# A change to a kernel

A Trainium2 kernel in Tile. Each change is traced through the code before it is run; then its result is given, and at the end why.

## The inputs

From the reference program:

~~~python
kernel_name = 'mk_metaformer_d4_conv_nhwc96_8481a1'
~~~

The reference program's inputs, by name, type and shape:

~~~text
x: float32 [4, 64, 64, 96]
L0_conv_ln_gamma: float32 [96]
L0_conv_ln_beta: float32 [96]
L0_conv_W_in: float32 [96, 4896]
L0_conv_b_in: float32 [4896]
L0_conv_W_out: float32 [96, 96]
L0_conv_b_out: float32 [96]
L0_ffn_W1: float32 [384, 96]
L0_ffn_b1: float32 [384]
L0_ffn_W2: float32 [96, 384]
L0_ffn_b2: float32 [96]
L1_conv_in_proj_w: float32 [384, 96]
L1_conv_conv_w: float32 [192, 1, 3, 3]
L1_conv_conv_b: float32 [192]
L1_conv_x_proj_weight: float32 [4, 38, 192]
L1_conv_dt_projs_weight: float32 [4, 192, 6]
L1_conv_dt_projs_bias: float32 [4, 192]
L1_conv_A_logs: float32 [768, 16]
L1_conv_Ds: float32 [768]
L1_conv_out_norm_w: float32 [192]
L1_conv_out_norm_b: float32 [192]
L1_conv_out_proj_w: float32 [96, 192]
L1_ffn_W1: float32 [384, 96]
L1_ffn_b1: float32 [384]
L1_ffn_W2: float32 [96, 384]
L1_ffn_b2: float32 [96]
L2_conv_in_proj_w: float32 [384, 96]
L2_conv_conv_w: float32 [192, 1, 3, 3]
L2_conv_conv_b: float32 [192]
L2_conv_x_proj_weight: float32 [4, 38, 192]
L2_conv_dt_projs_weight: float32 [4, 192, 6]
L2_conv_dt_projs_bias: float32 [4, 192]
L2_conv_A_logs: float32 [768, 16]
L2_conv_Ds: float32 [768]
L2_conv_out_norm_w: float32 [192]
L2_conv_out_norm_b: float32 [192]
L2_conv_out_proj_w: float32 [96, 192]
L2_ffn_W1: float32 [384, 96]
L2_ffn_b1: float32 [384]
L2_ffn_W2: float32 [96, 384]
L2_ffn_b2: float32 [96]
L3_conv_in_proj_w: float32 [384, 96]
L3_conv_conv_w: float32 [192, 1, 3, 3]
L3_conv_conv_b: float32 [192]
L3_conv_x_proj_w: float32 [4, 38, 192]
L3_conv_dt_w: float32 [4, 192, 6]
L3_conv_dt_b: float32 [4, 192]
L3_conv_A_logs: float32 [768, 16]
L3_conv_Ds: float32 [768]
L3_conv_ln_g: float32 [192]
L3_conv_ln_b: float32 [192]
L3_conv_out_proj_w: float32 [96, 192]
L3_ffn_W1: float32 [384, 96]
L3_ffn_b1: float32 [384]
L3_ffn_W2: float32 [96, 384]
L3_ffn_b2: float32 [96]
~~~

## The kernel

This version passes the check below. Parts that the changes do not touch are left out, as marked.

~~~python
from contextlib import ExitStack
import numpy as np
import concourse.bass as bass
import concourse.tile as tile
from concourse import mybir
from concourse._compat import with_exitstack
from concourse.masks import make_identity
F32 = mybir.dt.float32
F16 = mybir.dt.float16
BF16 = mybir.dt.bfloat16
F8 = mybir.dt.float8e5
AF = mybir.ActivationFunctionType
ALU = mybir.AluOpType
NB = 4
HW = 64
L = HW * HW
C = 96
NS = 16
DI = 192
R = 6
HID = 4 * C
T = 1024
MM = 512
G = MM // 128
NSTRIP = L // MM
SR = MM // HW
NSEG = L // T
PAD = HW + 2
CHUNKS = (((0, 0), (64, 1)), ((64, 0), (0, 1)), ((128, 0), (128, 1)))
NB3 = 96
NC2 = 2 * NS
XPW = NB3 + 2 * R
W_IN = 0
W_OUT = W_IN + 6 * 128
W_CW = W_OUT + 2 * C
W_CB = W_CW + 9 + 6
W_DTB = W_CB + 2
W_AL = W_DTB + 6
W_DS = W_AL + 6 * NS
W_LN = W_DS + 6
W_XP = W_LN + 4
W_SSM = W_XP + 6 * XPW
LG, LQ = C // 32, NS // 4
LT = LG * LQ
# ... lines 45 to 52 left out
F_N = F_B2 + C
class InOrder:
    def __init__(self, tc, engine):
        self.tc, self.engine, self.last = tc, engine, None
    def __getattr__(self, name):
        f = getattr(self.engine, name)
        def call(*a, **k):
            ins = f(*a, **k).ins
            if self.last is not None:
                self.tc.add_manual_dep(
                    ins,
                    self.last,
                    mybir.DependencyInfo(mybir.DependencyClass.NoSync, mybir.DependencyReason.DATA),
                    reason="in order",
                )
            self.last = ins.name
        return call
class Chain:
    def __init__(self, gen, need=False):
        self.gen, self.need, self.done = gen, need, False
@with_exitstack
def metaformer(ctx: ExitStack, tc: tile.TileContext, x, l0_ab, l0_rest, ssm, ffn, out):
    nc = tc.nc
    pe, act, dve, pool, sp = (
        InOrder(tc, e) for e in (nc.tensor, nc.scalar, nc.vector, nc.gpsimd, nc.sync)
    )
    pools = {
        n: ctx.enter_context(tc.tile_pool(name=f"sb{n}", bufs=n)) for n in (1, 2, 3, 4, 5, 6, 13)
    }
    dram = ctx.enter_context(tc.tile_pool(name="dram", bufs=6, space=bass.MemoryType.DRAM))
    pbc = ctx.enter_context(tc.tile_pool(name="pbc", bufs=2, space=bass.MemoryType.PSUM))
    def sb(bufs, tag, shape, dtype=F32):
        return pools[bufs].tile(shape, dtype, tag=tag, name=tag)
    def const(name, shape, dtype=F32):
        return pools[1].tile(shape, dtype, name=name)
    wides = []
    def wide():
        return wides[0].tile([128, T], F32, tag="bc", name="bc")
    banks = {"free": 2, "back": 0, "pool": pbc}
    def bank(name):
        banks["free"] -= 1
        return banks["pool"].tile([128, MM], F32, tag="ps", name=name)
    def release():
        banks["back"] += 1
    def settle():
        banks["free"] += banks["back"]
        banks["back"] = 0
    def pump(chain):
        if chain is None or chain.done:
            return False
        if callable(chain.need):
            if not chain.need():
                return False
        elif chain.need and banks["free"] < 1:
            return False
        try:
            chain.need = next(chain.gen)
        except StopIteration:
            chain.done = True
        return True
    def drain(chain, others=lambda: None, until=lambda: False):
        while chain is not None and not chain.done and not until():
            if not pump(chain):
                others()
            settle()
    ident = const("ident", [128, 128])
    make_identity(nc, ident)
    twice = const("twice", [128, 128])
    for k in range(2):
        p = slice(64 * k, 64 * k + 64)
        dve.tensor_copy(twice[p, 0:64], ident[p, p])
        dve.tensor_copy(twice[p, 64:128], ident[p, p])
    stacked = twice[:, 0:64]
    mod32 = sb(3, "h", [NB3, 32])
    dve.tensor_tensor(mod32, ident[0:NB3, 0:32], ident[0:NB3, 32:64], ALU.add)
    dve.tensor_tensor(mod32, mod32, ident[0:NB3, 64:96], ALU.add)
    sel = const("sel", [NB3, NS, 128], BF16)
    for n in range(NS):
        for k in range(2):
            at = NS * k + n
            dve.tensor_copy(
                sel[:, n, 64 * k : 64 * k + 64], mod32[:, at : at + 1].to_broadcast([NB3, 64])
            )
    fold = const("fold", [128, 32])
    dve.tensor_tensor(fold, ident[:, 0:32], ident[:, 32:64], ALU.add)
    dve.tensor_tensor(fold, fold, ident[:, 64:96], ALU.add)
    dve.tensor_tensor(fold, fold, ident[:, 96:128], ALU.add)
    ones = const("ones", [128, 1])
    pool.memset(ones, 1.0)
    minus = const("minus", [128, 1])
    pool.memset(minus, -1.0)
    small = {}
    for i, e in enumerate((1e-5, 1e-6)):
        small[e] = const(f"small{i}", [128, 1])
        pool.memset(small[e], e)
    ffw = []
    for layer in range(4):
# ... lines 150 to 160 left out
    class Norm:
        def __init__(self):
            t = sb(13, "norm", [128, 3, G])
            self.v, self.r, self.nm = (t[:, i, :] for i in range(3))
            self.known = False
        def measure(self, src, width, e):
            st = sb(5, "st", [128, G, 6])
            mv = sb(5, "mv", [128, G, 2])
            for g in range(G):
                dve.bn_stats(st[:, g, :], src[:, g, 0:width])
                if g % 2:
                    yield
# ... lines 173 to 175 left out
            act.activation(self.v, mv[:, :, 1], AF.Identity, bias=small[e])
            act.activation(self.nm, mv[:, :, 0], AF.Copy, scale=-1.0)
            pending.append(self)
        def settle(self):
            act.activation(self.r, self.r, AF.Exp, scale=-0.5)
            yield
            refine(self.r, self.v)
            pool.tensor_tensor(self.nm, self.nm, self.r, ALU.mult)
    pending = []
    def logarithms():
        for n in pending:
            act.activation(n.r, n.v, AF.Ln)
            n.known = True
        pending.clear()
    def refine(r, v):
        t = sb(5, "t", [128, G])
        pool.tensor_tensor(t, r, r, ALU.mult)
        pool.tensor_tensor(t, t, v, ALU.mult)
        pool.tensor_scalar(t, t, -0.5, 1.5, ALU.mult, ALU.add)
        pool.tensor_tensor(r, r, t, ALU.mult)
    def normalise(dst, src, width, r, nm):
        for g in range(G):
            act.activation(
                dst[:, g, 0:width],
                src[:, g, 0:width],
                AF.Identity,
                bias=nm[:, g : g + 1],
                scale=r[:, g : g + 1],
            )
    def transpose_strip(ps, src, lo, hi):
        for g in range(G):
            pe.transpose(ps[0 : hi - lo, 128 * g : 128 * g + 128], src[:, g, lo:hi], ident)
    def tokens(d, s):
        return d[s * MM : (s + 1) * MM, :].rearrange("(g p) c -> p g c", p=128)
    class Weights:
        def __init__(self, layer):
            self.layer, self.xp = layer, None
            self.w = sb(2, "w", [128, W_XP])
            sp.dma_start(out=self.w, in_=ssm[layer - 1, :, 0:W_XP])
        def derive(self):
            w = self.w
            self.decay = sb(2, "decay", [128, 6 * NS])
            act.activation(self.decay, w[:, W_AL:W_DS], AF.Exp)
            dve.tensor_scalar(self.decay, self.decay, -1.0, None, ALU.mult)
            skip = sb(2, "skip", [128, 3])
            dve.tensor_tensor(skip, w[:, W_DS : W_DS + 3], w[:, W_DS + 3 : W_DS + 6], ALU.add)
            self.skip = sb(2, "skipd", [128, 3, 64])
            for c in range(3):
                dve.tensor_scalar(self.skip[:, c, :], stacked, skip[:, c : c + 1], None, ALU.mult)
        def load_xp(self):
            if self.xp is None:
                self.xp = sb(1, "xp", [128, 6 * XPW])
                sp.dma_start(out=self.xp, in_=ssm[self.layer - 1, :, W_XP:W_SSM])
        def derive_taps(self, some):
            if 0 in some:
                self.lo = sb(1, "tap_lo", [128, 9, 128])
                self.hi = sb(1, "tap_hi", [128, 6, 128])
            for t in some:
                src, dst = (ident, self.lo[:, t, :]) if t < 9 else (twice, self.hi[:, t - 9, :])
                act.activation(dst, src, AF.Copy, scale=self.w[:, W_CW + t : W_CW + t + 1])
    weights = {}
    class Image:
        pass
    def join_orders(im, s, hold):
        yr, yc = hold["in"].pop(s)
        if s + 1 < NSTRIP:
            load_y(im, s + 1, hold)
        cols_a, part_c = hold["cols"]
        yt = sb(2, "yt", [128, G, DI])
        def join(ps, g):
            t0, r0 = 128 * g, SR * s + 2 * g
            o, hi = ps[:, g % 2, 0:128], ps[:, g % 2, 128:DI]
            pe.matmul(o, yr[:, t0 : t0 + 128], ident, start=True, stop=False)
            for r in range(2):
                v = cols_a.rearrange("p (c r) -> p r c", r=HW)[:, r0 + r, :]
                pe.matmul(o[64 * r : 64 * r + 64], v, ident, start=False, stop=True)
            yield
            pe.matmul(hi, yc[:, t0 : t0 + 128], ident[0:64, 0:64], start=True, stop=False)
            for r in range(2):
                for k in range(2):
                    p = slice(64 * k, 64 * k + 64)
                    v = part_c.rearrange("p (c r) -> p r c", r=HW)[p, r0 + r, :]
                    q = 64 * r + 32 * k
                    pe.matmul(
                        hi[q : q + 32], v, ident[p, p], start=False, stop=True, tile_position=(64 * k, q)
                    )
        for pair in range(2):
            ps = bank("y_t")[:, 0 : 2 * DI].rearrange("p (g c) -> p g c", g=2)
            yield from join(ps, 2 * pair)
            yield
            yield from join(ps, 2 * pair + 1)
            yield
            act.copy(yt[:, 2 * pair : 2 * pair + 2, :], ps)
            release()
            yield pair == 0
        yield
        norm = Norm()
        yield from norm.measure(yt, DI, 1e-5)
        hold["y", s] = yt, norm
    def mixer_out(im, layer, s, hold):
        w = weights[layer].w
        yt, norm = hold.pop(("y", s))
        zl, zh, xr = load_z(im, s)
        yield from norm.settle()
        yield
# ... lines 281 to 283 left out
        g = []
        for i, (a, b, z) in enumerate(((0, 128, zl), (128, 192, zh))):
            ps = bank("y_c")
            transpose_strip(ps, yt, a, b)
            yield
            v = sb(1, f"u{i}", [128, MM])
            m = b - a
            sc, bias = (w[0:m, W_LN + 2 * i + k : W_LN + 2 * i + k + 1] for k in range(2))
            act.activation(v[0:m], ps[0:m], AF.Identity, bias=bias, scale=sc)
            release()
            yield i == 0
            g.append(v)
# ... lines 296 to 300 left out
        yield True
        ps = bank("out_proj")
        for q in range(G):
            t = slice(128 * q, 128 * q + 128)
            o = ps[:, C * q : C * q + C]
            pe.matmul(o, g[0][:, t], w[:, W_OUT : W_OUT + C], start=True, stop=False)
            pe.matmul(o, g[1][0:64, t], w[0:64, W_OUT + C : W_OUT + 2 * C], start=False, stop=True)
            yield
        yield
        x1 = sb(2, "x1", [128, G, C])
        dve.tensor_tensor(x1, xr, ps[:, 0 : G * C].rearrange("p (g c) -> p g c", g=G), ALU.add)
        release()
        yield
        norm = Norm()
        yield from norm.measure(x1, C, 1e-5)
        hold["x", s] = x1, norm
    def load_x(im, s):
        xr = sb(2, "xr", [128, G, C])
        sp.dma_start(out=xr, in_=tokens(im.x, s))
        return xr
    def load_y(im, s, hold):
        t = slice(s * MM, (s + 1) * MM)
        yr, yc = sb(3, "pad0", [128, MM]), sb(3, "pad1", [64, MM])
        sp.dma_start(out=yc, in_=im.y[2, 0:64, t])
        sp.dma_start(out=yr[0:64], in_=im.y[0, 0:64, t])
        sp.dma_start(out=yr[64:128], in_=im.y[1, 0:64, t])
        hold["in"][s] = yr, yc
    def load_z(im, s):
        t = slice(s * MM, (s + 1) * MM)
        zl, zh = sb(2, "zl", [128, MM]), sb(2, "zh", [64, MM])
        sp.dma_start(out=zl, in_=im.z[0:128, t])
        sp.dma_start(out=zh, in_=im.z[128:DI, t])
        return zl, zh, load_x(im, s)
    def measure_x(im, s, hold):
        x1 = load_x(im, s)
        yield
        yield
        norm = Norm()
        yield from norm.measure(x1, C, 1e-5)
        hold["x", s] = x1, norm
    def feed_forward(im, layer, s, hold, dst):
        w1, w2, b = ffw[layer]
        x1, norm = hold.pop(("x", s))
# ... lines 344 to 348 left out
        yield True
        ps = bank("ff_xt")
        transpose_strip(ps, xh, 0, C)
        yield
# ... lines 353 to 355 left out
        dve.tensor_copy(xq, ps[0:C], saturate=False)
        release()
        yield True
        hq = sb(1, "hq", [128, 3, MM], F8)
        late = None
        for i in range(3):
            ps = bank("ff_h")
            pe.matmul(ps, w1[:, 128 * i : 128 * i + 128], xq, start=True, stop=True)
            if late is not None:
                pool.tensor_copy(hq[:, i - 1, :], late, saturate=False)
            yield
            h = sb(2, "ff_h", [128, MM], F16)
            act.copy(h, ps)
            release()
            late = sb(2, "ff_h2", [128, MM], F16)
            act.activation(late, h, AF.Relu, bias=b[:, i : i + 1])
# ... lines 372 to 374 left out
        yield True
        ps = bank("ff_y")
        for g in range(G):
            for i in range(3):
                pe.matmul(
                    ps[:, C * g : C * g + C],
                    hq[:, i, 128 * g : 128 * g + 128],
# ... lines 382 to 387 left out
        y = sb(1, "ff_y", [128, G, C], F16)
        act.copy(y, ps[:, 0 : G * C].rearrange("p (g c) -> p g c", g=G))
        release()
        yield
        pool.tensor_tensor(y, y, b[:, None, 3 : 3 + C].to_broadcast([128, G, C]), ALU.add)
# ... lines 393 to 396 left out
        yield
        sp.dma_start(out=tokens(dst, s), in_=x2)
        if layer < 3:
            yield
            norm = hold["norm", s] = Norm()
            yield from norm.measure(x2, C, 1e-6)
    def normalise_in(im, s, hold):
        xr = hold["in"].pop(s)
        if s + 1 < NSTRIP:
            hold["in"][s + 1] = load_x(im, s + 1)
        norm = hold.pop(("norm", s))
# ... lines 408 to 411 left out
        yield True
        ps = bank("in_xt")
        transpose_strip(ps, xh, 0, C)
        yield
        hold["xt"] = sb(1, "hq", [C, MM])
        act.copy(hold["xt"], ps[0:C])
        release()
    def project_in(im, layer, s, hold):
        w, xt = weights[layer].w, hold["xt"]
        pads = [sb(3, f"pad{i}", [128, SR + 2, PAD]) for i in range(2)]
        before = hold["pads"].get(s - 1)
        for i, p in enumerate(pads):
            pool.memset(p[:, :, 0:1], 0.0)
            pool.memset(p[:, :, PAD - 1 : PAD], 0.0)
            m = 128 if i == 0 else 64
            if s == 0:
                pool.memset(p[0:m, 0, :], 0.0)
            if s == NSTRIP - 1:
                pool.memset(p[0:m, SR + 1, :], 0.0)
        hold["pads"][s] = pads
        inner = slice(1, 1 + HW)
        for i, p in enumerate(pads):
            yield True
            ps = bank("in_proj")
            pe.matmul(ps, w[0:C, W_IN + 128 * i : W_IN + 128 * i + 128], xt, start=True, stop=True)
            yield
            v = ps.rearrange("p (h w) -> p h w", w=HW)
            m = 128 if i == 0 else 64
            act.copy(p[0:m, 1 : 1 + SR, inner], v[0:m])
            if i == 1:
                act.copy(p[64:128, 0:SR, inner], v[64:128])
            if before is not None:
                act.copy(before[i][0:m, SR + 1, inner], v[0:m, 0, :])
                act.copy(p[0:m, 0, inner], before[i][0:m, SR, inner])
            release()
        zs = []
        for i, m in ((0, 128), (1, 64)):
            yield True
            o = W_IN + 256 + 128 * i
            ps = bank("z")
            pe.matmul(ps[0:m], w[0:C, o : o + m], xt, start=True, stop=True)
            yield
            z = sb(2, "zl" if i == 0 else "zh", [m, MM])
            act.copy(z, ps[0:m])
            release()
            zs.append(z)
        hold["z"][s] = zs
    def take_in(im, layer, s, hold):
        yield from normalise_in(im, s, hold)
        yield
        yield from project_in(im, layer, s, hold)
    def gate_z(im, s, hold):
        if s < NSTRIP:
            for z in hold["z"][s]:
                act.activation(z, z, AF.Silu)
    def store_z(im, s, hold):
        if s < NSTRIP:
            t = slice(s * MM, (s + 1) * MM)
            for z, a in zip(hold["z"].pop(s), (0, 128)):
                sp.dma_start(out=im.z[a : a + z.shape[0], t], in_=z)
    def convolve(im, layer, s, hold):
        lo, hi = hold["pads"].pop(s)
        taps = weights[layer]
        w = taps.w
        raw = []
        groups = (
            [(taps.lo[:, t, :], lo[:, t // 3 : t // 3 + SR, t % 3 : t % 3 + HW]) for t in range(9)],
            [(taps.hi[:, t, :], hi[:, 0:SR, t : t + HW]) for t in range(3)]
            + [(taps.hi[0:64, 3 + t, :], hi[0:64, 2 : 2 + SR, t : t + HW]) for t in range(3)],
        )
        for i, group in enumerate(groups):
            ps = bank("conv")
            for at, (lhs, rhs) in enumerate(group):
                pe.matmul(ps, lhs, rhs, start=at == 0, stop=at == len(group) - 1)
                yield
            v = sb(1, f"u{i}", [128, MM])
            act.copy(v, ps)
            release()
            yield i == 0
            raw.append(v)
        for i, v in enumerate(raw):
            act.activation(v, v, AF.Silu, bias=w[:, W_CB + i : W_CB + i + 1])
        gate_z(im, s + 1, hold)
        yield
        yield
        store_z(im, s + 1, hold)
        t = slice(s * MM, (s + 1) * MM)
        cols_a, part_c = hold["cols"]
        sp.dma_start(out=im.u[0, 0:64, t], in_=raw[0][0:64])
        sp.dma_start(out=im.u[1, 0:64, t], in_=raw[0][64:128])
        sp.dma_start(out=im.u[2, 0:64, t], in_=raw[1][0:64])
        for p, src, dst, c0, nc_ in (
            (slice(0, 128), raw[0], cols_a, 0, HW),
            (slice(0, 64), raw[1], part_c, 0, HW // 2),
            (slice(64, 128), raw[1], part_c, HW // 2, HW // 2),
        ):
            pool.tensor_copy(
                dst[p].rearrange("p (c r) -> p r c", r=HW)[:, SR * s : SR * s + SR, :],
                src[p].rearrange("p (r c) -> p r c", c=HW)[:, :, c0 : c0 + nc_],
            )
            if p.start or p.stop == 128:
                yield
        if s == NSTRIP - 1:
            yield
            sp.dma_start(out=im.u[1, 64:128, :], in_=cols_a[0:64])
            sp.dma_start(out=im.u[0, 64:128, :], in_=cols_a[64:128])
            for k in range(2):
                sp.dma_start(
                    out=im.u[2, 64:128, k * L // 2 : (k + 1) * L // 2],
                    in_=part_c[64 * k : 64 * k + 64],
                )
    def between(im, layer, dst=None):
        hold = {"in": {}, "pads": {}, "z": {}}
        new = dram.tile([L, C], F32, tag="x", name="x") if dst is None else dst
        def columns():
            return sb(1, "cols_a", [128, L]), sb(1, "part_c", [128, L // 2])
        def first():
            if layer:
                cols_a, part_c = hold["cols"] = columns()
                sp.dma_start(out=cols_a[0:64], in_=im.y[1, 64:128, :])
                sp.dma_start(out=cols_a[64:128], in_=im.y[0, 64:128, :])
                for k in range(2):
                    sp.dma_start(
# ... lines 535 to 537 left out
                load_y(im, 0, hold)
            for _ in range(9 if layer else 3):
                yield
        yield [Chain(first())]
        done = {"y": 0, "x": 0, "end": 0}
        def joins():
            for s in range(NSTRIP):
                yield lambda: done["x"] > s - 2
                yield True
                yield from join_orders(im, s, hold)
                done["y"] += 1
        def mixers():
            for s in range(NSTRIP):
                yield lambda: done["end"] > s - 2 and (
                    layer == 0 or (done["y"] > s and hold["y", s][1].known)
                )
                if layer:
                    yield from mixer_out(im, layer, s, hold)
                else:
                    yield from measure_x(im, s, hold)
                done["x"] += 1
        def feeds():
            for s in range(NSTRIP):
                yield lambda: done["x"] > s and hold["x", s][1].known
                yield from feed_forward(im, layer, s, hold, new)
                done["end"] += 1
        yield [Chain(f()) for f in (feeds, mixers, joins)[: 3 if layer else 2]]
        if dst is not None:
            return
        def second():
            if layer + 1 not in weights:
                weights[layer + 1] = Weights(layer + 1)
                for _ in range(4):
                    yield
                weights[layer + 1].derive()
                for t in range(0, 15, 3):
                    yield
                    weights[layer + 1].derive_taps(range(t, t + 3))
            im.x = new
            im.u = dram.tile([3, 128, L], F32, tag="u", name="u")
            im.z = dram.tile([DI, L], F32, tag="z", name="z")
            hold["cols"] = columns()
            hold["in"][0] = load_x(im, 0)
            yield
            yield
        yield [Chain(second())]
        done = {"in": 0, "out": 0}
        def takes():
            for s in range(NSTRIP):
                yield lambda: done["out"] > s - 3
                yield from take_in(im, layer + 1, s, hold)
                done["in"] += 1
        def convolves():
            yield lambda: done["in"] > 0
            gate_z(im, 0, hold)
            yield
            yield
            store_z(im, 0, hold)
            for s in range(NSTRIP):
                yield lambda: done["in"] > min(s + 1, NSTRIP - 1)
                yield True
                yield from convolve(im, layer + 1, s, hold)
                done["out"] += 1
        yield [Chain(f()) for f in (convolves, takes)]
    class Job:
        def __init__(self, rounds, rate=1.4, patience=17):
            self.rounds, self.rate, self.credit = rounds, rate, 0.0
            self.patience, self.waited = patience, 0
            self.chains, self.done = [], False
        def step(self):
            self.credit = min(self.credit + self.rate, 3.0)
            while self.credit >= 1 and not self.done:
                self.credit -= 1
                while not self.done and all(c.done for c in self.chains):
                    if pending:
                        break
                    self.chains = next(self.rounds, None)
                    self.done = self.chains is None
                if self.done:
                    break
                if any([pump(c) for c in self.chains]) or not pending:
                    self.waited = 0
                    continue
                self.waited += 1
                if self.waited >= self.patience:
                    logarithms()
                    self.waited = 0
        def finish(self, eager=False):
            while not self.done:
                self.step()
                if eager and pending:
                    logarithms()
                settle()
    class Item:
        def __init__(self, im, layer, d, seg, chunk):
            self.im, self.layer, self.d, self.seg, self.chunk = im, layer, d, seg, chunk
            self.first, self.last = (seg == 0, seg == NSEG - 1) if d == 0 else (seg == NSEG - 1, seg == 0)
    class Segment:
        pass
    def load_segment(item):
        sg = Segment()
        t = slice(item.seg * T, (item.seg + 1) * T)
        sg.steps = False
        sg.us = [sb(4, "u", [128, T]) for _ in range(3)]
        for c in range(3):
            sp.dma_start(out=sg.us[c], in_=item.im.u[c, :, t])
        weights[item.layer].load_xp()
        sg.bs = sb(2, "bs", [NB3, T], BF16)
        sg.cs = dram.tile([NC2, T], F32, tag="cs", name="cs")
        return sg
    def prepare_segment(item, sg):
        xp = weights[item.layer].xp
        rows = sg.rows = sb(1, "rows", [128, T])
        for k in range(2):
            cols = slice(k * MM, (k + 1) * MM)
            ps = bank("x_proj")
            for c in range(3):
                o = (3 * item.d + c) * XPW
                pe.matmul(
                    ps[0:XPW], xp[:, o : o + XPW], sg.us[c][:, cols], start=c == 0, stop=c == 2
                )
                if c:
                    yield
            bs = sg.bs[:, cols]
            act.copy(rows[0:XPW, cols], ps[0:XPW])
            sg.steps = k == 1
            act.copy(bs[0:32], ps[0:32])
            yield
            rem = rows[64:96, cols]
            dve.tensor_tensor(rem, ps[0:32], bs[0:32], ALU.subtract)
            release()
            yield
            for p in (32, 64):
                act.copy(bs[p : p + 32], rem)
            yield k == 0
        sp.dma_start(out=sg.cs, in_=rows[NC2 : 2 * NC2])
        pool.tensor_tensor(sg.bs[64:96], rows[64:96], sg.bs[64:96], ALU.subtract)
    def prepare_chunk(item):
        w, sg = weights[item.layer].w, item.sg
        i = 3 * item.d + item.chunk
        bias = w[:, W_DTB + i : W_DTB + i + 1]
        f = w[NB3 : NB3 + 2 * R, W_IN + 128 * i : W_IN + 128 * (i + 1)]
        delta, du = sb(2, "delta", [128, T]), sb(2, "du", [128, T])
        for k in range(2):
            cols = slice(k * MM, (k + 1) * MM)
            ps = bank("dt_proj")
            pe.matmul(ps, f, sg.rows[NB3 : NB3 + 2 * R, cols], start=True, stop=True)
            yield
            act.activation(delta[:, cols], ps, AF.Identity, bias=bias)
            release()
            yield k == 0
        act.activation(delta, delta, AF.Softplus)
# ... lines 690 to 694 left out
    def next_segment(items):
        sg = load_segment(items[0])
        for i in items:
            i.sg = sg
        yield
        yield
        yield True
        yield from prepare_segment(items[0], sg)
    def scans(stages, jobs, pac):
        items = [
            Item(im, layer, d, seg if d == 0 else NSEG - 1 - seg, chunk)
            for im, layer in stages
            for d in range(2)
            for seg in range(NSEG)
            for chunk in range(3)
        ]
        at = lambda q: items[q] if 0 <= q < len(items) else None
        sg = load_segment(items[0])
        for i in items[:3]:
# ... lines 714 to 716 left out
        tiles = [(i, n) for i in items for n in range(NS)]
        last = len(tiles) - 1
        live = {}
        carries = {}
        per = 2 * NSEG * 3
        def start(i):
            if i.first:
                carries[i.chunk] = sb(2, f"carry{i.chunk}", [128, NS])
                pool.memset(carries[i.chunk], 0.0)
            i.carry = carries[i.chunk]
        def c_rows(k):
            i, n = tiles[k]
            c = live[k, "c"] = sb(6, "c", [128, T])
            for half in range(2):
                row = NS * half + n
                sp.dma_start(
                    out=c[64 * half : 64 * half + 64],
                    in_=i.sg.cs[row : row + 1, :].to_broadcast([64, T]),
                )
        def decays(k):
            i, n = tiles[k]
            da = live[k, "da"] = sb(3, "da", [128, T])
            at = (3 * i.d + i.chunk) * NS + n
            act.activation(da, i.delta, AF.Exp, scale=weights[i.layer].decay[:, at : at + 1])
        def b_rows(k):
            i, n = tiles[k]
            b = live[k, "b"] = wide()
            for half in range(2):
                cols = slice(half * MM, (half + 1) * MM)
                pe.matmul(
                    b[:, cols], sel[:, n, :], i.sg.bs[:, cols], start=True, stop=True
                )
        def scan(k, beside):
# ... lines 750 to 753 left out
            h = live[k, "h"] = sb(3, "h", [128, T])
            step = slice(None, None, -1 if i.d else 1)
            dve.tensor_tensor_scan(
                h[:, step],
# ... lines 758 to 763 left out
        def carry(k):
            i, n = tiles[k]
            if not i.last:
                end = 0 if i.d else T - 1
                act.copy(i.carry[:, n : n + 1], live[k, "h"][:, end : end + 1])
        def times_c(k):
            i, n = tiles[k]
            c = live[k, "c"]
            pool.tensor_tensor(c, live.pop((k, "h")), c, ALU.mult)
        def add_quarters(i, v, lhs, start, stop):
            for k in range(2):
                for j in range(2):
                    p = slice(64 * j, 64 * j + 64)
                    o = 64 * (j ^ k)
                    pe.matmul(
                        i.acc[o : o + 64, j * MM : (j + 1) * MM],
                        lhs[p],
                        v[p, k * MM : (k + 1) * MM],
                        start=start,
                        stop=stop,
                        tile_position=(64 * j, o),
                    )
        def accumulate(k):
            i, n = tiles[k]
            h = live.pop((k, "c"))
            if n == 0:
                i.acc = pac.tile([128, T], F32, tag="acc", name="acc")
                if i.d == 0:
                    add_quarters(i, i.sg.us[i.chunk], weights[i.layer].skip[:, i.chunk, :], True, False)
                else:
                    add_quarters(i, i.yf, stacked, True, False)
            add_quarters(i, h, stacked, False, n == NS - 1)
        def take(i):
            i.y = sb(2, "y", [128, T])
            act.copy(i.y, i.acc)
        def store(i):
            for j in range(2):
                for k in range(2):
                    o = 64 * (j ^ k)
                    t = i.seg * T + k * MM
                    sp.dma_start(
                        out=i.im.y[i.chunk, 64 * j : 64 * j + 64, t : t + MM],
                        in_=i.y[o : o + 64, j * MM : (j + 1) * MM],
                    )
# ... lines 808 to 815 left out
        def work():
            while working and working[0].done:
                working.pop(0)
            if working:
                working[0].step()
        for k in range(last + 5):
            q, n = divmod(k, NS)
            if k <= last:
                item = items[q]
                nxt = at(q + 1)
                if n == 0:
                    if q % per == 0:
                        item.im.y = dram.tile([3, 128, L], F32, tag="y", name="y")
                        working += jobs[q // per]
                    if item.chunk == 2:
                        drain(segment, work, lambda: nxt.sg.steps)
                    chain = Chain(prepare_chunk(nxt), True) if nxt is not None else None
                if item.chunk == 1 and n == 4 and at(q + 2) is not None:
                    if q % per == per - 2:
                        for job in jobs[q // per][:1]:
                            while not job.done:
                                work()
                                settle()
                    segment = Chain(next_segment(items[q + 2 : q + 5]))
                if n == 8 and nxt is not None:
                    start(nxt)
                if n == 8 and nxt is not None and nxt.d == 1:
                    nxt.yf = sb(2, "y", [128, T])
                    sp.dma_start(out=nxt.yf, in_=nxt.im.y[nxt.chunk, :, nxt.seg * T : (nxt.seg + 1) * T])
            def beside():
                pump(chain)
                pump(segment)
                if n == 13:
                    drain(chain, work)
                    if item.chunk == 2:
                        drain(segment, work)
                work()
            full = items[(k - 4) // NS] if k >= 4 and (k - 4) % NS == NS - 1 else None
            if full is not None:
                take(full)
# ... lines 856 to 876 left out
    def gated(images, job, pac):
        blocks = [sb(4, "u", [128, T]) for _ in range(4)] + [sb(2, "w", [128, T])]
        for i, v in enumerate(blocks):
            n = min(T, 3 * LT * 128 - i * T)
            sp.dma_start(out=v[0:C, 0:n], in_=l0_ab[:, i * T : i * T + n])
        rest = sb(1, "e", [128, T])
# ... lines 883 to 885 left out
        def block(kind, i):
            b = kind * LT + i
            return blocks[b // 8][0:C, b % 8 * 128 : b % 8 * 128 + 128]
        def col(i):
            return bias[:, i : i + 1]
        b_out = bias[:, L0_BO - L0_BIAS : L0_N - L0_BIAS]
        class Strip:
            pass
        def load(im, s):
            st = Strip()
            st.im, st.s = im, s
            st.xr = sb(2, "x1", [128, G, C])
            sp.dma_start(out=st.xr, in_=tokens(im.src, s))
            return st
        def prepare(st):
            norm, again = Norm(), Norm()
# ... lines 902 to 915 left out
            yield
            act.activation(again.r, again.r, AF.Exp, scale=-0.5)
            yield
            refine(again.r, again.v)
# ... lines 920 to 924 left out
            yield True
            ps = bank("l0_xt")
            transpose_strip(ps, xh, 0, C)
            yield
            at = 3 * LT + 2
            rows = sb(1, ("rows", "xp")[st.s % 2], [C, 2, MM])
            st.xn, st.gate = rows[:, 0, :], rows[:, 1, :]
            act.activation(
                st.xn, ps[0:C], AF.Identity, bias=col(at + 2)[0:C], scale=col(at + 1)[0:C]
            )
            release()
            yield True
            ps = bank("l0_gate")
            pe.matmul(ps[0:C], rest[0:C, L0_GATE : L0_GATE + C], st.xn, start=True, stop=True)
            yield
            act.activation(st.gate, ps[0:C], AF.Sigmoid, bias=col(at)[0:C])
            release()
            pair = [sb(2, t, [128, T]) for t in ("delta", "du", "y")]
            st.delta = [pair[0][:, 0:MM], pair[0][:, MM:T], pair[2][:, 0:MM]]
            st.du = [pair[1][:, 0:MM], pair[1][:, MM:T], pair[2][:, MM:T]]
            one = sb(6, "c", [128, T])
            for kind in range(2):
                yield True
                ps = bank("l0_dv")
                o = kind * C
                pe.matmul(ps[0:C], rest[0:C, o : o + C], st.xn, start=True, stop=True)
                yield
                b = col(3 * LT + kind)[0:C]
                if kind == 0:
                    act.activation(one[0:C, 0:MM], ps[0:C], AF.Identity, bias=b)
                else:
                    dve.scalar_tensor_tensor(
                        one[0:C, MM:T], ps[0:C], b, one[0:C, 0:MM], ALU.add, ALU.mult
                    )
                release()
            yield
            for dst, cols in ((st.delta, slice(0, MM)), (st.du, slice(MM, T))):
                for g in range(LG):
                    for q in range(4):
                        sp.dma_start(
                            out=dst[g][32 * q : 32 * q + 32], in_=one[32 * g : 32 * g + 32, cols]
                        )
        def finish(st):
            y = sb(6, "c", [C, MM])
            dve.tensor_tensor(y, st.gate, acc[0:C], ALU.mult)
            xr = sb(2, "yt", [128, G, C])
            sp.dma_start(out=xr, in_=tokens(st.im.src, st.s))
            yield
            for g in range(G):
                pool.tensor_tensor(xr[:, g, :], xr[:, g, :], b_out, ALU.add)
            yield True
            ps = bank("l0_out")
            for g in range(G):
                pe.matmul(
                    ps[:, C * g : C * g + C],
                    y[:, 128 * g : 128 * g + 128],
# ... lines 981 to 987 left out
            )
            release()
            yield
            sp.dma_start(out=tokens(st.im.x, st.s), in_=xr)
        acc = pac.tile([128, MM], F32, tag="sum", name="sum")
        strips = [(im, s) for im in images for s in range(NSTRIP)]
        st = load(*strips[0])
        drain(Chain(prepare(st)))
        ahead = ending = None
        def project(t):
            st, i = t["st"], t["i"]
            t["ab"] = wide()
            for kind in range(2):
                pe.matmul(
                    t["ab"][:, kind * MM : (kind + 1) * MM], block(kind, i), st.xn, start=True, stop=True
                )
        def recur(t):
            st, i, ab = t["st"], t["i"], t["ab"]
            g = i // LQ
            da = sb(3, "da", [128, T])[:, 0:MM]
            dve.scalar_tensor_tensor(da, ab[:, 0:MM], col(i), st.delta[g], ALU.add, ALU.mult)
            db = ab[:, MM:T]
            dve.scalar_tensor_tensor(db, db, col(LT + i), st.du[g], ALU.add, ALU.mult)
            h = t["h"] = sb(3, "h", [128, T])[:, 0:MM]
            dve.tensor_tensor_scan(
                h, da, db, initial=st.carry[:, i : i + 1], op0=ALU.mult, op1=ALU.add
            )
        def project_c(t):
            t["c"] = pac.tile([128, MM], F32, tag="c", name="c")
            pe.matmul(t["c"], block(2, t["i"]), t["st"].xn, start=True, stop=True)
        def times_c(t):
            st, i, h = t["st"], t["i"], t["h"]
            act.copy(st.carry[:, i : i + 1], h[:, MM - 1 : MM])
            c = sb(6, "c", [128, T])[:, 0:MM]
            act.activation(c, t["c"], AF.Identity, bias=col(2 * LT + i))
            pool.tensor_tensor(c, h, c, ALU.mult)
            t["h"] = c
        def accumulate(three):
            for t in three:
                g, q = divmod(t["i"], LQ)
                pe.matmul(
                    acc[32 * g : 32 * g + 32],
                    fold,
                    t["h"],
                    start=q == 0,
                    stop=q == LQ - 1,
                    tile_position=(0, 32 * g),
                )
        order = [LQ * g + q for q in range(LQ) for g in range(LG)]
        tiles = [(im, s, i) for im, s in strips for i in order]
        made = {}
        current, coming, carry = None, st, None
        def make(k):
            nonlocal current, coming, ahead, carry
            if k >= len(tiles):
                return
            im, s, i = tiles[k]
            if i == 0:
                drain(ahead, help_job)
                current = coming
                if s == 0:
                    carry = sb(2, "l0_carry", [128, LT])
                    pool.memset(carry, 0.0)
                    im.x = dram.tile([L, C], F32, tag="x", name="x")
                current.carry = carry
                ahead = None
                if k // LT + 1 < len(strips):
                    coming = load(*strips[k // LT + 1])
                    ahead = Chain(prepare(coming))
            made[k] = {"st": current, "i": i}
            project(made[k])
        def help_job():
            if job is not None and not job.done:
                job.step()
        make(0)
        for k in range(len(tiles) + 2):
            make(k + 1)
            if k < len(tiles):
                recur(made[k])
            if 0 <= k - 1 < len(tiles):
                project_c(made[k - 1])
                times_c(made[k - 1])
            if k > LG and (k - 2) % LG == LG - 1:
                three = [made.pop(j) for j in range(k - 1 - LG, k - 1)]
                accumulate(three)
# ... lines 1073 to 1075 left out
            for c in (ending, ahead, ahead, ahead):
                if c is not None:
                    pump(c)
            if k >= NSTRIP * LT and job is not None:
                job.step()
            settle()
# ... lines 1082 to 1084 left out
    images = [Image() for _ in range(NB)]
    for i, im in enumerate(images):
        im.src = x[i * L : (i + 1) * L, :]
        im.dst = out[i * L : (i + 1) * L, :]
    with tc.tile_pool(name="pbig", bufs=2, space=bass.MemoryType.PSUM) as wides_pool:
        wides.append(wides_pool)
        with tc.tile_pool(name="pl0", bufs=1, space=bass.MemoryType.PSUM) as pl0:
            gated(images, Job(between(images[0], 0), 2.6, patience=1), pl0)
        stages = [(im, layer) for layer in range(1, 4) for im in images]
        jobs = []
        for at in range(len(stages)):
            jobs.append([])
            if at + 1 < len(stages):
                im, layer = stages[at + 1]
                jobs[-1].append(Job(between(im, layer - 1), 1.6))
            for im in {10: images[:2], 11: images[2:3]}.get(at, ()):
                jobs[-1].append(Job(between(im, 3, im.dst), 2.6))
        with tc.tile_pool(name="pac", bufs=1, space=bass.MemoryType.PSUM) as pac:
            scans(stages, jobs, pac)
    with tc.tile_pool(name="pend", bufs=6, space=bass.MemoryType.PSUM) as pend:
        banks.update(free=6, back=0, pool=pend)
# ... lines 1106 to 1108 left out
    def tiles(v):
        v = v.reshape(*v.shape[:-2], LG, 32, LQ, 4)
        n = v.ndim
        v = v.transpose(*range(n - 4), n - 4, n - 2, n - 1, n - 3)
        return v.reshape(*v.shape[:-4], LT, 128)
# ... lines 1114 to 1125 left out
def _chunks(v):
    v = v.reshape(2, 2, DI, -1)
    v = [np.concatenate([v[:, o, c : c + 64] for c, o in halves], 1) for halves in CHUNKS]
    return np.stack(v, 1).transpose(2, 0, 1, 3)
def _scan(in_w, conv_w, conv_b, xp_w, dt_w, dt_b, A_logs, Ds, ln_w, ln_b, out_w):
    w = np.zeros((128, W_SSM), np.float32)
    twice = np.r_[128:DI, 128:DI]
# ... lines 1133 to 1153 left out
    taps = conv_w.reshape(DI, 9)
# ... lines 1155 to 1164 left out
def _ffn(W1, b1, W2, b2):
    w = np.zeros((128, F_N), np.float32)
    w[:C, :HID] = W1.T
    w[:, F_W2:F_B1] = W2.T.reshape(3, 128, C).transpose(1, 0, 2).reshape(128, -1)
    w[:, F_B1:F_B2] = b1.reshape(3, 128).T
    w[:, F_B2:F_N] = b2
    return w
# ... lines 1172 to 1179 left out
def kernel(**inputs):
# ... lines 1181 to 1196 left out
    args = [nc.dram_tensor(n, a.shape, mybir.dt.from_np(a.dtype), kind="ExternalInput").ap() for n, a in arrays.items()]
    args.append(nc.dram_tensor("out_0", (NB * L, C), F32, kind="ExternalOutput").ap())
# ... lines 1199 to 1203 left out
~~~

## The check

Each version is built for the chip and then run in the instruction-level simulator with its race detector on. The run must end, and the outputs must be finite and agree with the reference within bounds. A version can fail by a data race, a semaphore race, a deadlock, NaN or inf, wrong values, a read of memory that it has not written, or a refusal by the build. The simulator fills memory that was never written with NaN and refuses most reads of bytes that still belong to an earlier tile. Tile gives a tile its slot at its first write; tiles of one tag take their slots in the order in which the code first writes them, while other ready work may be reordered; a deadlock over slots is found when the kernel is built.

## Change 1, to the kernel above

~~~diff
--- before.py
+++ after.py
@@ -228,11 +228,11 @@
                 sp.dma_start(out=self.xp, in_=ssm[self.layer - 1, :, W_XP:W_SSM])
         def derive_taps(self, some):
             if 0 in some:
-                self.lo = sb(1, "tap_lo", [128, 9, 128])
-                self.hi = sb(1, "tap_hi", [128, 6, 128])
+                self.taps = sb(1, "taps", [128, 15, 64])
             for t in some:
-                src, dst = (ident, self.lo[:, t, :]) if t < 9 else (twice, self.hi[:, t - 9, :])
-                act.activation(dst, src, AF.Copy, scale=self.w[:, W_CW + t : W_CW + t + 1])
+                act.activation(
+                    self.taps[:, t, :], stacked, AF.Copy, scale=self.w[:, W_CW + t : W_CW + t + 1]
+                )
     weights = {}
     class Image:
         pass
@@ -471,21 +471,53 @@
                 sp.dma_start(out=im.z[a : a + z.shape[0], t], in_=z)
     def convolve(im, layer, s, hold):
         lo, hi = hold["pads"].pop(s)
-        taps = weights[layer]
-        w = taps.w
+        w, taps = weights[layer].w, weights[layer].taps
         raw = []
-        groups = (
-            [(taps.lo[:, t, :], lo[:, t // 3 : t // 3 + SR, t % 3 : t % 3 + HW]) for t in range(9)],
-            [(taps.hi[:, t, :], hi[:, 0:SR, t : t + HW]) for t in range(3)]
-            + [(taps.hi[0:64, 3 + t, :], hi[0:64, 2 : 2 + SR, t : t + HW]) for t in range(3)],
-        )
-        for i, group in enumerate(groups):
+        half = MM // 2
+        def rows(k, first):
+            return slice(first + SR // 2 * k, first + SR // 2 * (k + 1))
+        def tap_lo(ps, t):
+            for k in range(2):
+                for j in range(2):
+                    p, o = slice(64 * j, 64 * j + 64), 64 * (j ^ k)
+                    pe.matmul(
+                        ps[o : o + 64, half * k : half * (k + 1)],
+                        taps[p, t, :],
+                        lo[p, rows(k, t // 3), t % 3 : t % 3 + HW],
+                        start=t == 0,
+                        stop=t == 8,
+                        tile_position=(64 * j, o),
+                    )
+        def tap_hi(ps, t):
+            m, first = (128, 0) if t < 3 else (64, 2)
+            for k in range(2):
+                pe.matmul(
+                    ps[64 * k : 64 * k + 64, 0:half],
+                    taps[0:m, 9 + t, :],
+                    hi[0:m, rows(k, first), t % 3 : t % 3 + HW],
+                    start=t == 0,
+                    stop=t == 5,
+                    tile_position=(0, 64 * k),
+                )
+        for i, (tap, n) in enumerate(((tap_lo, 9), (tap_hi, 6))):
             ps = bank("conv")
-            for at, (lhs, rhs) in enumerate(group):
-                pe.matmul(ps, lhs, rhs, start=at == 0, stop=at == len(group) - 1)
-                yield
+            for t in range(n):
+                tap(ps, t)
+                if t % 2:
+                    yield
+            yield
             v = sb(1, f"u{i}", [128, MM])
-            act.copy(v, ps)
+            if i == 0:
+                act.copy(v[:, 0:half], ps[:, 0:half])
+                for j in range(2):
+                    act.copy(v[64 * j : 64 * j + 64, half:MM], ps[64 - 64 * j : 128 - 64 * j, half:MM])
+            else:
+                for k in range(2):
+                    for j in range(2):
+                        act.copy(
+                            v[64 * j : 64 * j + 64, half * k : half * (k + 1)],
+                            ps[64 * k : 64 * k + 64, 0:half],
+                        )
             release()
             yield i == 0
             raw.append(v)
~~~

### Trace

1. Hunks in order.
   - `derive_taps`: tags `tap_lo` [128,9,128] and `tap_hi` [128,6,128] (pool of one buffer) become `taps` [128,15,64]. The source is `stacked`, and the scale column is still `W_CW + t`.
   - `convolve` head: `w, taps` are read from `weights[layer]`, and the `groups` tuple goes. `half` is 256 and `rows(k, first)` selects 4 of the strip's rows.
   - `tap_lo`: four matmuls per tap, K=64 and M=64, into one bank, at four tile positions.
   - `tap_hi`: two matmuls per tap, M=64, into columns 0:256 of one bank, at (0,0) and (0,64).
   - Loop: yields are fewer, and the evacuation is split into three or four `act.copy` calls.

2. Is every tap written under the new name before its read? `self.taps` is made when `0 in some`. `second()` runs `for t in range(0, 15, 3)` with `derive_taps(range(t, t + 3))`, so t = 0..2, 3..5, up to 12..14 all write. `second` is a round that must be done before `convolves` is pumped. Nothing in the printed lines still uses `.lo` or `.hi` of Weights; in `convolve` those names are pad tiles. Per partition the tag takes 15·64·4 = 3840 bytes against 4608 + 3072 before, so space shrinks.

3. Is the diagonal right? `stacked = twice[:, 0:64]`, and each half of it is `ident[p, p]`, a 64 identity. So `taps[64j:64j+64, t, :]` is diag of the weights on those partitions. For `tap_lo`, the former full diagonal splits into two such blocks. For `tap_hi` with t<3, K=128 sums partitions c and 64+c into output c, which is what `twice` did for each half of its 128 columns. The weights agree.

4. Are the moving views inside the pads? Pads are [SR+2=10, 66]. For lo, k=0, t=0 gives rows 0:4 and columns 0:64; k=1, t=8 gives rows 6:10 and columns 2:66. For hi, t=3..5 uses `first`=2: rows 2:6 and 6:10, columns t%3 onward, as the removed `hi[0:64, 2:2+SR, t:t+HW]`. Each is 4·64 = 256 elements, equal to `half`. In bounds.

5. Are the operand positions legal? For `tap_lo` the pairs are:
   - (k0,j0): operands at 0, output at 0, position (0,0).
   - (k0,j1): operands at 64, output at 64, position (64,64).
   - (k1,j0): operands at 0, output at 64, position (0,64).
   - (k1,j1): operands at 64, output at 0, position (64,0).

   Each position equals the start partitions of its operands and output, as required. `tap_hi` at (0,64k) outputs at 64k. Legal.

6. Do the copies put the quarters back? For k=0, j lands at partitions 64j, so the straight copy of columns 0:256 is right. For k=1, j lands at 64·(1−j), and the source `ps[64 - 64 * j : 128 - 64 * j, half:MM]` is just that. For hi, both duplicates of half k come from `ps[64k:64k+64, 0:half]`. Columns 256:512 of the hi bank are unwritten but also unread.

7. Which written-bits does `start` affect in `tap_lo`? The Trainium skill's PSUM page says that a first matmul clears bits over the whole 2 KiB bank in each 32-partition quadrant its output covers, not only over its own columns. `ps` is [128,512] F32, exactly one bank. At t=0 all four matmuls have `start=t == 0` true:
   - (0,0): clears quadrants 0,1; writes columns 0:256 and sets their bits.
   - (0,1): clears quadrants 2,3; writes columns 0:256 and sets them.
   - (1,0): output 64:128, columns 256:512. Clears quadrants 2,3 over the bank, so the bits of (0,1) go.
   - (1,1): output 0:64, columns 256:512. Clears quadrants 0,1, so the bits of (0,0) go.

   The data of columns 0:256 remains, with bits clear.

8. What does t=1 do? `start` is false. (0,0) and (0,1) write columns 0:256 where the bits are clear, so they overwrite: tap 0 is lost there. The bits are set again. (1,0) and (1,1) find bits set on columns 256:512 and add. At t=4 all four add, and at t=8 likewise. At the end columns 0:256 hold taps 1..8 and columns 256:512 hold taps 0..8. No later line adds tap 0 back; the three copies move the sums to `v`.

9. Could the issue order save it? `pe` is an `InOrder` wrapper, and that page states that matmuls start and complete in program order, so the clearing follows the first two writes every time. No line places the later starts elsewhere.

10. Does `tap_hi` share the fault? k=0 covers quadrants 0,1 and k=1 covers quadrants 2,3. The two starts touch separate quadrants, so t=1..5 accumulate properly.

11. Can row tiles collide? (64,64) and (0,64) run in sequence on one bank and the same quadrants from different row tiles, which the skill calls a collision when simultaneous, with queue order alone not enough. The unchanged `join` issues `tile_position=(64 * k, q)` for k=0,1 into one bank and quadrant as well. Since that version meets the same detector, a report here is less likely, though on silicon this stays a hazard. It is left open as possible.

12. Do yields and bank counts hold? `bank("conv")` and `release()` stay paired, and `yield i == 0` still asks for a free bank before the second. Lo gives yields at t=1,3,5,7 plus one. The gates in `takes` and `convolves` depend on `done` counts, not yield counts. No new cycle.

13. How large is the error? Every strip, channel and layer 1 to 3 loses the upper-left kernel tap for its first four rows, through `raw[0]`, which feeds channels 0:128, before SiLU and the scans. Values stay finite, since the overwrite stores a valid product.

14. Weighing. The lost first tap in columns 0:256 is certain on every schedule; the row-tile conflict is only possible. The forecast is a run to the end with finite outputs beyond the bounds, from the second `start=True` in the same bank and quadrants.

Verdict before the run: it gives wrong values (chance of passing: 4 in 100).

### Result

The version failed with a data race.

~~~text
PsumBankConflict: PSUM bank conflict (core 0): PE WRITE(conv_6197) and the earlier PE WRITE(conv_6197) both use PSUM bank 0, partitions 64-95, and nothing orders them: the earlier instruction is PE instruction #1353 and engine PE is only synchronized with PE instructions through #1345. PSUM collision: two Tensor Engine matmuls from different row tiles (stationary operands at SBUF partitions 64 and 0, tiling mode 64x64) write the same PSUM bank quadrant (partitions 64-127 and 64-127) without ordering. The PE array runs different row tiles of one tiling mode concurrently; on trn2 this is NRT error 1004 (PSUM_COLLISION) at 4 or more fp32 columns per matmul and silently wrong sums at 1-2 columns.
Prior Instruction I-6199 :  PE Matmult out=[dt.float32@conv_6197_set+32768:[[512, 64], [1, 256]]] in=[dt.float32@pad0_5840_set+42240:[[660, 64], [66, 4], [1, 64]], dt.float32@taps_5668_set+61440:[[960, 64], [1, 64]]] start_tensor_calc=True stop_tensor_calc=False tile_size=(64, 64) tile_position=(64, 64) 
Current Instruction I-6200 :  PE Matmult out=[dt.float32@conv_6197_set+33024:[[512, 64], [1, 256]]] in=[dt.float32@pad0_5840_set+264:[[660, 64], [66, 4], [1, 64]], dt.float32@taps_5668_set:[[960, 64], [1, 64]]] start_tensor_calc=True stop_tensor_calc=False tile_size=(64, 64) tile_position=(0, 64) 
~~~

## Trying a fix

Step 11 names this collision: I-6199 at (64, 64) and I-6200 at (0, 64) meet in conv_6197, partitions 64-127. Its `join` comparison fails, since `q` separates the quadrants there. The repair needs `o = 64 * j`, one row tile per quadrant, and one start per quadrant against step 8's loss.

~~~diff
--- before.py
+++ after.py
@@ -480,10 +480,10 @@
             for k in range(2):
                 for j in range(2):
-                    p, o = slice(64 * j, 64 * j + 64), 64 * (j ^ k)
+                    p, o = slice(64 * j, 64 * j + 64), 64 * j
                     pe.matmul(
                         ps[o : o + 64, half * k : half * (k + 1)],
                         taps[p, t, :],
                         lo[p, rows(k, t // 3), t % 3 : t % 3 + HW],
-                        start=t == 0,
+                        start=t == 0 and k == 0,
                         stop=t == 8,
                         tile_position=(64 * j, o),
@@ -509,7 +509,5 @@
             v = sb(1, f"u{i}", [128, MM])
             if i == 0:
-                act.copy(v[:, 0:half], ps[:, 0:half])
-                for j in range(2):
-                    act.copy(v[64 * j : 64 * j + 64, half:MM], ps[64 - 64 * j : 128 - 64 * j, half:MM])
+                act.copy(v, ps)
             else:
                 for k in range(2):
~~~

Row tile 0 writes only partitions 0-63 and row tile 64 only 64-127, so no quadrant has two row tiles. The `k == 0` starts clear each quadrant before `k == 1` overwrites its own columns, and later taps add. All quarters now lie in place for one copy. Bank counts stay the same. The remaining risks are a start-less first write that the check refuses, and a fault in `tap_hi` that the first one hid. A pass is likely. Chance of passing: 88 in 100.

The patched version stopped with an error in the simulator.

~~~text
RuntimeError: I-6268: start=False matmul into conv_6197 outside an open accumulation group in that PSUM bank (none started, already stopped, or the data belongs to another group): missing start=True?
~~~

### A second try, on top of the first

The first try's cause held: the collision is gone, but its patch fell short over `stop`. The message says that I-6268, a `start=False` matmul into conv_6197, found no open group in its bank. In the first run the k=0, j=1 and k=1, j=0 matmuls of t=0 were I-6199 and I-6200; the patch left their order alone, so the start-less writes at t=0 most likely passed, and I-6268 lies far later. At t=8 the line `stop=t == 8` is true for k=0, which closes the group that both column halves of a quadrant now share; k=1 then adds with `start=False` after that stop. With one start per quadrant at k=0, a repair can supply one stop per quadrant, on its last matmul, k=1 at t=8. `tap_hi` has one matmul per tap and quadrant, so its flags already pair.

~~~diff
--- before.py
+++ after.py
@@ -486,5 +486,5 @@
                         lo[p, rows(k, t // 3), t % 3 : t % 3 + HW],
                         start=t == 0 and k == 0,
-                        stop=t == 8,
+                        stop=t == 8 and k == 1,
                         tile_position=(64 * j, o),
                     )
~~~

Each row tile now opens its group at t=0, k=0 and closes it at t=8, k=1, with all 18 matmuls of its quadrants in between, so none falls outside an open group. The copy follows the last of them. A risk is a check that wants the stop on columns 0:256 as well, and `tap_hi` and the later layers may not have run yet. The bank-wide wording of the message makes a pass likely. Chance of passing: 86 in 100.

The patched version passed the check.

The run confirms that the patched version builds, ends and agrees with the reference; it was not run on a chip. Both flag edits were run only together with the new layout. The first try's "The repair needs `o = 64 * j`" is too strong: a separate bank for each row tile would also part the writes. The patch cures the fault and keeps the 64-wide taps, but `tap_lo` gives up positions (0, 64) and (64, 0).

## Why change 1 failed

The deciding rule is in the first message and in the Trainium skill's PSUM page: two TensorE writes from different row tiles of one tiling mode must not overlap in one bank and quadrant, and queue order does not prevent that. Before the change each tap was one matmul 128 columns wide from row position 0, so no second row tile wrote the bank.

The second run adds the simulator's rule for groups, as its message puts it: for these matmuls, one without `start` needs an open group in its bank and quadrant, so here the stop belongs on the last matmul that shares the group. By the same page `last_mm` has no observable effect on hardware, so that refusal is the simulator's alone.

A chip would be harmed by the collision: the page reports error 1004 at 4 or more columns, and here there are 256 (not run).

The trace in hindsight. Step 11 went wrong. It named the very pair and the rule, then downgraded it because `join` supposedly does the same. That was not checked by numbers. In `join`, `q = 64 * r + 32 * k` gives outputs at 0 and 64 for k=0 and at 32 and 96 for k=1, so the two row tiles of that loop never meet in a quadrant. `add_quarters` is protected otherwise: its output columns `j * MM : (j + 1) * MM` of a [128, T] F32 tile put each row tile j in its own 2 KiB bank. Either expression would have shown how existing code keeps row tiles apart and the new code does not.

Step 14 then ranked the collision as merely possible, although back-to-back matmuls with no wait meet the checker's condition at t=0, before any output is compared.

The lost tap of steps 7 and 8 follows from the written-bits rule and is likely a real second fault, but was not run to a comparison. The patched version lacks it: `start=t == 0 and k == 0` clears each quadrant once, before the second half is written.

To carry over. When a matmul is split into row tiles, list bank and 32-partition quadrant for each output: different row tiles of one tiling mode must not share both without ordering, even at disjoint columns. Compute the same list for any existing code cited as precedent. Where the matmuls of two column halves interleave in one bank and quadrant, give only the first of them all the start and, for the simulator's group check, only the last one the stop.
